# A change to a kernel

A Trainium2 kernel in raw Bass. Each change is traced through the code before it is run; then its result is given, and at the end why.

## The inputs

The reference program's inputs, by name, type and shape:

~~~text
x: float32 [2500, 512]
src: int32 [40000]
dst: int32 [40000]
edge_type_10: int32 [40000]
edge_weight: float32 [40000]
L0_gnn_Wq: float32 [2, 512, 512]
L0_gnn_bq: float32 [2, 512]
L0_gnn_Wk: float32 [2, 512, 512]
L0_gnn_bk: float32 [2, 512]
L0_gnn_Wv: float32 [2, 512, 512]
L0_gnn_bv: float32 [2, 512]
L0_gnn_Ws: float32 [2, 512, 512]
L0_gnn_bs: float32 [2, 512]
L0_gnn_W1: float32 [512, 1024]
L0_gnn_b1: float32 [1024]
L0_gnn_W2: float32 [1024, 512]
L0_gnn_b2: float32 [512]
L0_gnn_ln_g: float32 [512]
L0_gnn_ln_b: float32 [512]
~~~

## The kernel

This version passes the check below. Parts that the changes do not touch are left out, as marked.

~~~python
import concourse.bass as bass
from concourse import mybir
from contextlib import ExitStack
F32 = mybir.dt.float32
F32R = mybir.dt.float32r
U8 = mybir.dt.uint8
BF16 = mybir.dt.bfloat16
I32 = mybir.dt.int32
ALU = mybir.AluOpType
ACT = mybir.ActivationFunctionType
AX = mybir.AxisListType
P = 128
NODES, EDGES, C, HEADS, LAYERS = 2500, 40000, 512, 8, 2
HID = 2 * C
D = C // HEADS
KC = C // P
FC = HID // P
BLOCKS = -(-NODES // P)
ROWS = BLOCKS * P
TPS = 2
# ... lines 21 to 26 left out
SCORE_STEPS = -(-FINE // TPS)
STEPS = SCORE_STEPS
# ... lines 29 to 32 left out
SLOTS = CT * P
HALF = 8
TAIL = SCORE_STEPS % HALF
BODY = 2 * HALF
USES = BODY + 1
HALVES = -(-STEPS // HALF)
# ... lines 39 to 41 left out
RING, V_RING = HALF, BODY
# ... lines 43 to 48 left out
AGG = C + HEADS
XS = 4
# ... lines 51 to 57 left out
GB = 4
GROUPS = BLOCKS // GB
GN = GB * P
ZS = 4
# ... lines 62 to 70 left out
class Phase:
    def __init__(self, nc, stack, tag):
        self.nc, self.stack, self.tag, self.sems = nc, stack, tag, []
    def sb(self, name, shape, dt=F32):
        return self.stack.enter_context(self.nc.sbuf_tensor(f"{self.tag}_{name}", shape, dt))
    def ps(self, name, shape):
        return self.stack.enter_context(self.nc.psum_tensor(f"{self.tag}_{name}", shape, F32))
    def sem(self, name):
        self.sems.append(self.nc.alloc_semaphore(f"{self.tag}_{name}"))
        return self.sems[-1]
# ... lines 81 to 96 left out
        ph = Phase(nc, stack, "const")
# ... lines 98 to 124 left out
        ph = Phase(nc, stack, "keys0")
        KS = 4
        w_k = [ph.sb(f"w_k_{part}", [P, KC, C], F32R) for part in ("hi", "lo")]
# ... lines 128 to 130 left out
        xt = ph.sb("xt", [P, XS, 2, KC, P], F32R)
        k_out = ph.sb("k_out", [P, KS, C])
        raw = ph.sb("raw", [P, 2, KC, C])
        flat_xt = lambda b, part: xt[:, b % XS, part].rearrange("p c n -> p (c n)")
        matrices = (k.Wk, k.Wq, k.Wv, k.Ws)
        split_at = (w_k, k.wq, k.w_v, k.w_skip)
        bias_rows = (k.bq, k.bv, k.bs)
        half = lambda i: slice(i * KC // 2, (i + 1) * KC // 2)
# ... lines 139 to 149 left out
        before, sizes_before = ph.sb("before", [P, BLOCKS, BLOCKS]), ph.sb("sizes_before", [P, 2, BLOCKS, BLOCKS])
# ... lines 151 to 182 left out
        xt_ps = [ph.ps(f"xt_ps{i}", [P, C]) for i in range(2)]
        out_ps = [ph.ps(f"out_ps{i}", [P, C]) for i in range(2)]
        big = ph.ps("big", [P, 3 * 512])
# ... lines 186 to 189 left out
        k_hi, k_lo, w_hi, w_lo = (ph.sem(n) for n in ("k_hi", "k_lo", "w_hi", "w_lo"))
        bias_in, rows_in, rows_hi, rows_split, rows_put = (ph.sem(n) for n in ("bias_in", "rows_in", "rows_hi", "rows_split", "rows_put"))
        x_in = [ph.sem(f"x_in{u}") for u in range(XS)]
        turned, hi_ready, lo_ready, product, out_done = (ph.sem(n) for n in ("turned", "hi_ready", "lo_ready", "product", "out_done"))
# ... lines 194 to 434 left out
                def low_part(b):
                    dve.wait_ge(hi_ready, b + 1)
                    v.tensor_tensor(flat_xt(b, 1), xt_ps[b % 2][:], flat_xt(b, 0).bitcast(F32), ALU.subtract).then_inc(lo_ready, 1)
# ... lines 438 to 630 left out
                def weight_low(i):
                    dve.wait_ge(w_hi, i)
                    v.tensor_tensor(split_at[i][1][:], raw[:, i % 2], split_at[i][0][:].bitcast(F32), ALU.subtract)
# ... lines 634 to 693 left out
def gather_rows(nc, k, pool, table, rows, sources, index, held, first_index, wait_index, asked, arrived, rows_used, used, steps,
                begun=0, unrolled=0):
    n = HALF * TPS
    turns = index.shape[1]
    halves = steps // HALF
    nc.gpsimd.tensor_copy(index[:, 0:held, :], sources[:, 0:held * n].rearrange("p (h n) -> p h n", n=n)).then_inc(first_index, 1)
    pool.wait_ge(first_index, 1)
    def gather_half(half, turn, times, n_steps=HALF):
        wait_index(half, turn, times)
        for s in range(n_steps):
            count = used(turn, times, s)
            if not isinstance(count, int) or count > 0:
                pool.wait_ge(rows_used, count)
            pool.sem_inc(asked, 1)
            for t in range(TPS):
                at = bass.IndirectOffsetOnAxis(ap=index[:, turn, s * TPS + t:s * TPS + t + 1], axis=0)
                nc.gpsimd.indirect_dma_start(rows(turn, times, s)[:, t, :], None, table, at).then_inc(arrived(turn, times, s), 16)
# ... lines 711 to 719 stand in the diff
        gather_half(halves, halves % turns, halves // turns, steps % HALF)
def score(nc, k, layer):
    with ExitStack() as stack:
        ph = Phase(nc, stack, f"score{layer}")
# ... lines 724 to 727 left out
        rows = in_work(RING * TPS * C).rearrange("p (r t n) -> p r t n", t=TPS, n=C)
# ... lines 729 to 731 left out
        if later:
            with ExitStack() as early:
                early.enter_context(nc.sbuf_tensor("score_pad", [P, BLOCKS * 2 * C - 2 * KC * C], F32))
# ... lines 735 to 741 left out
        xt = ph.sb("xt", [P, 2, 2, KC, P], F32R)
# ... lines 743 to 756 left out
        if later:
            w_raw_in = [ph.sem("w_raw_in0"), ph.sem("w_raw_in1")]
            w_hi, w_lo = ph.sem("w_hi"), ph.sem("w_lo")
            matrices, split_at = (k.Wv, k.Ws), (k.w_v, k.w_skip)
# ... lines 761 to 935 left out
                def weight_low(i):
                    dve.wait_ge(w_hi, i + 1)
                    nc.vector.tensor_tensor(split_at[i][1][:], w_raw[:, i], split_at[i][0][:].bitcast(F32), ALU.subtract
                                            ).then_inc(w_lo, 1)
                def body(it, sides, weights=False):
                    for h in range(len(sides)):
                        half = 2 * it + h
                        n = BODY * it + HALF * h
                        ends = len(sides) == 1
                        steps = TAIL if ends else HALF
                        step = None
                        for s in range(steps):
                            before, step = step, dve.snap(n + (s + RING + 1))
                            multiply(step, s, half + 1)
                            if s == 0 and not ends:
                                nc.vector.tensor_copy(index[:, 1 - h, :], sources[:, bass.ds((half + 1) * HALF * TPS, HALF * TPS)]
                                                      ).then_inc(index_ready, 1)
                            if weights and h == 0 and s in (0, 2):
                                weight_low(s // 2)
                            if s > 0:
                                add_up(n + s - 1, before, s - 1)
                            if s == 1 and sides[h][0]:
                                take_skip(half)
                            if s == 3 and sides[h][1]:
                                q_low(half + 1)
                        add_up(n + steps - 1, step, steps - 1)
# ... lines 962 to 993 left out
                def body(it, sides, weights=False):
                    ends = len(sides) == 1
                    for s in range(TAIL if ends else BODY):
                        half = 2 * it + s // HALF
                        n = BODY * it + s
                        if s % HOT_STEPS == HOT_STEPS - 1 and not (ends and s >= TAIL - 2 * HOT_STEPS + 1):
                            ahead = s % HALF // HOT_STEPS + 2
                            act.wait_ge(multiplied, n + RING + 1)
                            one_hot(PAIRS * half + ahead, ahead % LOCALS, ahead % 2, half + ahead // LOCALS + 1)
                        if weights and s == 0:
                            weight_high(1)
                        if s % HALF == 2 and sides[s // HALF][0]:
                            q_hi(half + 1)
                        if s % HALF == (6 if sides[s // HALF][0] else 3) and sides[s // HALF][1]:
                            take_v(half)
# ... lines 1009 to 1015 left out
def last_stage(nc, k, ph):
    c = k.coll
# ... lines 1018 to 1032 stand in the diff
    const_in = ph.sem("const_in")
    y_in, y_ready = [ph.sem("y_in0"), ph.sem("y_in1")], ph.sem("y_ready")
    y_steps = ph.sem("y_res_steps")
    w_hi, w2_lo = ph.sem("w2_hi"), ph.sem("w2_lo")
# ... lines 1037 to 1040 left out
    stored = [ph.sem(f"stored{i}") for i in range(ZS)]
# ... lines 1042 to 1050 left out
    def load_turned(sp, m):
        g, i = m // GB, m % GB
        if i == 0:
            all_stored(sp, g)
            if g >= 2:
                sp.wait_ge(h_product, FC * (g - 1))
        node = node_of(sp, m)
        for part in range(2):
            sp.dma_start(yt[g % 2][part][:, :, i * P:(i + 1) * P].bitcast(F32),
                         k.xt_d[bass.ds(node, P), part * C:(part + 1) * C].rearrange("p (c n) -> p c n", c=KC)
                         ).then_inc(c.yt_in[g % 2], 16)
# ... lines 1062 to 1074 left out
        rows = min(P, NODES - m * P)
# ... lines 1076 to 1081 left out
        for part in range(GB):
# ... lines 1083 to 1130 left out
        marks, roots = [0], [0]
# ... lines 1132 to 1137 left out
        def inverse_root(scale):
            roots[0] += 1
            dve.wait_ge(std_known, roots[0])
            return mark(v.reciprocal(scale[:, 1], scale[:, 0]))
        def moments(b):
            j = b % 2
            after(mark(v.bn_stats(z_stats[:, j], z[:, b % ZS, :])))
            last = v.bn_aggr(z_mean_var[:, j], z_stats[:, j])
            if j == 1:
                last.then_inc(var_known, 1)
# ... lines 1148 to 1199 left out
        at = slice(i * KC, (i + 1) * KC)
        nc.scalar.activation(w2[0][:, at], c.w2_raw[:, at], ACT.Copy).then_inc(w_hi, 1)
    def scalar(act, last_block):
        roots = [0]
# ... lines 1204 to 1225 left out
    def tensor(pe, turn_last):
# ... lines 1227 to 1239 left out
        def result(g, i):
# ... lines 1241 to 1244 left out
            for f in range(FC):
                if i == 0:
                    pe.wait_ge(h_split, FC * g + f + 1)
                    if g == 0 and f % KC == 0:
                        pe.wait_ge(w2_lo, f // KC + 1)
# ... lines 1250 to 1259 left out
    mlp = Shared()
    mlp.sync, mlp.gpsimd, mlp.vector, mlp.scalar, mlp.tensor = sync, gpsimd, vector, scalar, tensor
    mlp.load_turned, mlp.w2_high = load_turned, w2_high
    return mlp
def soften_collect(nc, k, layer, scored):
# ... lines 1265 to 1270 stand in the diff
            with ExitStack() as early:
                k.h = [early.enter_context(nc.sbuf_tensor(f"mlp_h_{part}", [P, FC, GN], F32R)) for part in ("hi", "lo")]
        seeds = [ph.sb(f"seeds{i}", [1, HEADS, CHUNKS]) for i in range(2)]
# ... lines 1274 to 1278 left out
        with ExitStack() as early:
            others = [early.enter_context(nc.sbuf_tensor(f"coll{layer}_others{i}", [P, SLOTS], BF16)) for i in range(2)]
        hot = ph.sb("hot", [P, HOTS, HOT_STEPS * TPS, P])
        ev = ph.sb("ev", [P, EVS, TPS, AGG])
# ... lines 1283 to 1289 stand in the diff
        inv = ph.sb("inv", [P, HEADS])
        with ExitStack() as early:
            fwd, bwd = (early.enter_context(nc.sbuf_tensor(f"coll{layer}_{n}", [P, SLOTS], F32)) for n in ("fwd", "bwd"))
        if more:
            w_k = [ph.sb(f"w_k_{part}", [P, KC, C], F32R) for part in ("hi", "lo")]
            with ExitStack() as once:
                raw = once.enter_context(nc.sbuf_tensor("coll_raw", [P, 2, KC // 2, C], F32))
                rows_raw = once.enter_context(nc.sbuf_tensor("coll_rows_raw", [BIASES, C], F32))
                rows_hi, rows_lo = (once.enter_context(nc.sbuf_tensor(f"coll_rows_{part}", [BIASES, C], F32R)) for part in ("hi", "lo"))
            xt = ph.sb("xt", [P, 2, 2, KC, P], F32R)
            x, skip = ph.sb("x", [P, C]), ph.sb("skip", [P, C])
            k_out = ph.sb("k_out", [P, 2, C])
            half_rows = lambda i: slice(i * KC // 2, (i + 1) * KC // 2)
            matrices, split_at = (k.Wk, k.Wq), (w_k, k.wq)
            bias_rows = (k.bq, k.bv, k.bs, k.bk)
        else:
            of_order, place_19 = [ph.sb(f"of_order{i}", [1, BLOCKS]) for i in range(3)], ph.sb("place_19", [1, 1])
            order_mod = ph.sb("order_mod", [1, BLOCKS], I32)
# ... lines 1308 to 1320 stand in the diff
        big, small, cols = flat_banks[:, 0:6 * 512], banks[:, 6, 0:2 * P], banks[:, 6, 2 * P:2 * P + 2]
        n_sums = 2
# ... lines 1323 to 1328 left out
        out_ps, xt_ps = [banks[:, 4, :], banks[:, 5, :]], banks[:, 6, :]
        e_ps = banks[:, 7, 0:2 * HALF * TPS * HEADS].rearrange("p (u t h) -> p u t h", u=2, h=HEADS)
        iota_ps = banks[:, 7, 512 - P:512]
        inv_ps = banks[:, 7, 2 * HALF * TPS * HEADS:2 * HALF * TPS * HEADS + HEADS]
# ... lines 1333 to 1337 left out
        less_max, raised, back, steps = ph.sem("less_max"), ph.sem("raised"), ph.sem("back"), ph.sem("steps")
# ... lines 1339 to 1345 left out
        hot_ready, ev_dve, ev_act = ph.sem("hot_ready"), ph.sem("ev_dve"), ph.sem("ev_act")
# ... lines 1347 to 1349 left out
        if more:
            raw_in = [ph.sem("raw_in0"), ph.sem("raw_in1")]
            w_hi, w_lo = ph.sem("w_hi"), ph.sem("w_lo")
# ... lines 1353 to 1355 left out
        else:
            raw_in, w2_in = [ph.sem("raw_in0"), ph.sem("raw_in1")], ph.sem("w2_in")
            w_hi, w_lo, columns_in = ph.sem("w_hi"), ph.sem("w_lo"), ph.sem("columns_in")
# ... lines 1359 to 1365 stand in the diff
        xt_stored = [ph.sem(f"xt_stored{u}") for u in range(2)]
# ... lines 1367 to 1391 stand in the diff
            if in_head(n):
                i = n - V_RING
                return k.wq[i // 2][:, i % 2 * TPS:(i % 2 + 1) * TPS, :].bitcast(F32)
# ... lines 1395 to 1402 stand in the diff
        def steps_by(j, lone):
            pure = (j + 1) * (TILES - lone) // (BLOCKS * TPS)
# ... lines 1405 to 1418 left out
        def wait_from(eng, sem, count):
            if not isinstance(count, int) or count > 0:
                eng.wait_ge(sem, count)
        def node_block(eng, j):
# ... lines 1423 to 1429 stand in the diff
            k.coll.all_taken, k.coll.w1_split, k.coll.all_weighed = (e_taken, HALVES), (w_lo, KC), (ev_dve, weighed_by(STEPS - 1))
            mlp = last_stage(nc, k, ph)
        with nc.Block(no_gpsimd_drain=more) as block:
            @block.gpsimd
            def _(pool):
                def gathered(turn, times, s):
                    return (2 * V_RING * times if isinstance(times, int) else LATE) + HALF * turn + s
                def weighed(turn, times, s):
# ... lines 1438 to 1441 left out
                    return 2 * USES * times + weighed_by(slot_before(LATE + n) - LATE)
                gather_rows(nc, k, pool, k.v_d, lambda turn, times, s: slot_rows(gathered(turn, times, s)), k.step_src[:], index, TURNS - 1,
# ... lines 1444 to 1449 stand in the diff
                n = HALF * TPS
                for i in range(2):
                    sp.dma_start(others[i][:], k.others_d[i]).then_inc(others_in, 16)
                def load(half, turn):
                    sp.dma_start(index[:, turn, :], k.step_src[:, bass.ds(half * n, n)]).then_inc(index_in[turn], 16)
                def load_when_free(half, turn, times=None):
                    count = USES + uses_before(turn - (TURNS - 1))
                    sp.wait_ge(ev_dve, count if times is None else 2 * USES * times + count)
                    load(half, turn % TURNS)
                def load_raw(m, i):
                    w = matrices[m][layer + 1].rearrange("(c p) n -> p c n", p=P)
                    sp.dma_start(raw[:, i], w[:, half_rows(i)]).then_inc(raw_in[i], 16)
                def first_node(j):
                    return sp.snap(node_block(sp, j) * P)
                def load_skip(j):
                    node = first_node(j)
                    wait_from(sp, x_ready, j)
                    sp.dma_start(skip[:], k.skip_d[layer][bass.ds(node, P), :]).then_inc(skip_in, 16)
                def store_xt(j, u):
                    node = first_node(j)
                    sp.wait_ge(lo_ready, j + 2)
                    sp.dma_start(k.xt_d[bass.ds(node, P), :], xt[:, u].rearrange("p a c n -> p (a c n)").bitcast(F32)
                                 ).then_inc(xt_stored[u], 16)
# ... lines 1473 to 1489 left out
                if not more:
                    def load_w1(i):
                        sp.dma_start(w1_raw[:, i], k.W1[i * P:(i + 1) * P, :]).then_inc(raw_in[i % 2], 16)
                    def store_n(j):
                        node = first_node(j)
                        sp.wait_ge(n_ready, j + 1)
                        sp.dma_start(k.y_d[bass.ds(node, P), :], n_rows[:]).then_inc(n_stored, 16)
                    def norms_in(half, turn, times=None):
                        if times is not None:
                            load_when_free(half + (TURNS - 1), turn + TURNS - 1, times)
                        elif half + TURNS - 1 < HALVES:
                            load_when_free(half + TURNS - 1, half + TURNS - 1)
                        store_xt(half - (READY + 2), turn % 2)
                        store_n(half - (READY + 1))
# ... lines 1504 to 1511 stand in the diff
                        sp.dma_start(b1[:], k.b1.rearrange("(c p) -> p c", p=P)).then_inc(columns_in, 16)
# ... lines 1513 to 1515 left out
                    load_skip(1)
# ... lines 1517 to 1533 stand in the diff
                    store_n(BLOCKS - 1)
                    store_xt(BLOCKS - 1, 1)
                    mlp.sync(sp)
                else:
# ... lines 1538 to 1543 left out
                    for i in range(2):
                        sp.wait_ge(w_lo, i + 1)
                        load_raw(1, i)
                    sp.wait_ge(rows_split, 1)
                    for i in range(BIASES):
                        for part, at in ((rows_hi, 32 * i), (rows_lo, 32 * i + 1)):
                            sp.dma_start(k.bias[at:at + 1, :].bitcast(F32), part[i:i + 1, :].bitcast(F32)).then_inc(rows_put, 16)
# ... lines 1551 to 1570 left out
            def _(pe):
# ... lines 1572 to 1579 left out
                nc.tensor.matmul(small[0:1, P:2 * P], bwd[:, 0:1], k.ident[:], start=True, stop=True).then_inc(ends_turned, 1)
# ... lines 1581 to 1586 left out
                for n in range(QUARTS + 1):
# ... lines 1588 to 1594 stand in the diff
                        if n > 4:
# ... lines 1596 to 1599 left out
                def turn(j):
                    if more:
                        pe.wait_ge(x_ready, j + 1)
                    else:
                        pe.wait_ge(n_ready, j + 1)
# ... lines 1605 to 1612 stand in the diff
                            pe.wait_ge(lo_ready, j + 2)
# ... lines 1614 to 1618 left out
                def body(it, turns, products, n_steps=BODY):
                    for s in range(n_steps):
                        h = s // HALF
                        if s % HOT_STEPS == 0:
                            pe.wait_ge(hot_ready, BODY // HOT_STEPS * it + s // HOT_STEPS + 1)
                        step = pe.snap(USES * it + (s + 2 + USES))
                        pe.wait_ge(ev_dve, step)
# ... lines 1626 to 1640 left out
                        if products[h]:
# ... lines 1642 to 1649 stand in the diff
                    with pe.Fori(2, LOOPS) as it:
# ... lines 1651 to 1665 left out
            def _(dve):
# ... lines 1667 to 1721 left out
                def weigh(n, s, times, half):
                    if s % HALF == 0:
                        dve.wait_ge(e_placed, half + 1)
                    fixed = isinstance(n, int)
                    at = n if fixed else STEADY + s
                    if in_head(at):
# ... lines 1728 to 1734 stand in the diff
                        slot_rows(at).rearrange("p t (h d) -> p t h d", d=D),
                        e_ps[:, s // HALF, s % HALF * TPS:(s % HALF + 1) * TPS, :].unsqueeze(3).to_broadcast([P, TPS, HEADS, D]),
                        ALU.mult).then_inc(ev_dve, 2 if s == 0 else 1)
                def block_sums(node_block):
                    return k.work[:, bass.ds(node_block * AGG, AGG)]
                def add(it, u, own):
                    at = block_sums(own).rearrange("p (b n) -> p b n", b=2)
                    dve.wait_ge(summed, USES * it + (u + EVS + 1))
                    dve.wait_ge(added, USES * it + (u + USES + n_sums))
# ... lines 1744 to 1756 stand in the diff
                def assemble(j, own, part):
                    sums_at, total = (block_sums(own)[:, at] for at in (slice(0, C), slice(C, AGG)))
# ... lines 1759 to 1765 stand in the diff
                        v.tensor_tensor(x[:].rearrange("p (h d) -> p h d", h=HEADS), sums_at.rearrange("p (h d) -> p h d", h=HEADS),
                                        inv_ps.unsqueeze(2).to_broadcast([P, HEADS, D]), ALU.mult).then_inc(x_steps, 1)
                    else:
                        dve.wait_ge(x_steps, 3 * j + 3)
                        dve.wait_ge(skip_in, 16 * (j + 1))
                        v.tensor_tensor(x[:], x[:], skip[:], ALU.add).then_inc(x_ready, 1)
                def low_part(j, u):
                    dve.wait_ge(hi_ready, j + 1)
                    v.tensor_tensor(flat_xt(u, 1), xt_ps, flat_xt(u, 0).bitcast(F32), ALU.subtract).then_inc(lo_ready, 1)
                def moments(j, part):
                    if part == 0:
# ... lines 1777 to 1782 stand in the diff
                    v.reciprocal(y_scale[:, 1:2], y_scale[:, 0:1]).then_inc(root_known, 1)
                    dve.wait_ge(root_known, j + 1)
                    v.scalar_tensor_tensor(y_scale[:, 2:3], mean_var[:, 0:1], -1.0, y_scale[:, 1:2], ALU.mult, ALU.mult
                                           ).then_inc(scale_known, 1)
                def order_of_last_stage():
# ... lines 1788 to 1798 left out
                    v.tensor_copy(order_mod[:], up[:]).then_inc(order_known, 1)
                dve.sem_inc(summed, EVS)
                dve.sem_inc(added, USES + n_sums)
                dve.sem_inc(lo_ready, 1)
# ... lines 1803 to 1810 left out
                weigh(0, 0, 1, 0)
# ... lines 1812 to 1818 stand in the diff
                        h, at = s // HALF, s % HALF
                        if not (last and s >= n_steps - 2):
                            weigh(n + 2, (s + 2) % BODY, it + (s + 2) // V_RING + 1, 2 * it + (s + 2) // HALF)
                        if at == 0:
                            owners = eight_values(nc, mybir.EngineType.DVE, k.block_row, n, BLOCKS - 1)
                        if s == 0:
                            add(it, 0, owners[0])
# ... lines 1826 to 1839 stand in the diff
                            j = 2 * it + h - READY
                            if at == 1:
# ... lines 1842 to 1867 stand in the diff
                    own = node_block(dve, j)
# ... lines 1869 to 1875 stand in the diff
                    low_part(j, 1)
                    mlp.vector(dve)
                else:
# ... lines 1879 to 1884 left out
                    dve.wait_ge(added, USES * LOOPS + LAST_STEPS + 1 + USES + n_sums)
                    own = node_block(dve, j)
                    for part in range(3):
                        assemble(j, own, part)
                    low_part(j, 1)
            @block.scalar
            def _(act):
# ... lines 1892 to 1914 left out
                def one_hot(pair, it, s):
# ... lines 1916 to 1924 left out
                    nc.scalar.activation(hot[:, slot], hot[:, slot], ACT.Relu, bias=k.ones[:, 0:1], scale=-1.0).then_inc(hot_ready, 1)
                def weight_high(m, i):
                    act.wait_ge(raw_in[i], 16 * (m + 1))
# ... lines 1928 to 1934 stand in the diff
                    nc.scalar.activation(rows_hi[:], rows_raw[:], ACT.Copy).then_inc(rows_high, 1)
                def high_part(j, u, stored):
# ... lines 1937 to 1939 left out
                    else:
# ... lines 1941 to 1946 stand in the diff
                def normalise(j):
                    act.wait_ge(scale_known, j + 1)
                    wait_from(act, x_turned, j)
                    wait_from(act, n_stored, 16 * j)
                    nc.scalar.activation(n_rows[:], x[:], ACT.Identity, bias=y_scale[:, 2:3], scale=y_scale[:, 1:2]).then_inc(n_ready, 1)
                def gain_and_shift(j):
# ... lines 1953 to 1956 left out
                    last.then_inc(gained, 1)
                def take_k(j, u, stored):
# ... lines 1959 to 1965 stand in the diff
                        half = 2 * it + h
# ... lines 1967 to 1985 left out
                        if not more and weights and s in (7, 9, 11, 13):
# ... lines 1987 to 1997 stand in the diff
                        if takes[h] and at == 2:
                            take_k(half - (READY + 2), (h + READY) % 2, 16 * (it - 2))
# ... lines 2000 to 2004 left out
                none = (False, False)
                act.wait_ge(hot_ready, HOTS - 1)
                if not more:
                    both = (True, True)
# ... lines 2009 to 2019 stand in the diff
                    root(j - 1)
# ... lines 2021 to 2047 left out
def graph_attention(nc, x, src, dst, Wq, bq, Wk, bk, Wv, bv, Ws, bs, W1, b1, W2, b2, ln_g, ln_b, out):
# ... lines 2049 to 2051 left out
    k.W1, k.b1, k.W2, k.b2, k.ln_g, k.ln_b = W1, b1, W2, b2, ln_g, ln_b
# ... lines 2053 to 2059 left out
    with ExitStack() as stack:
        ph = Phase(nc, stack, "all")
        k.ident, k.iota_row, k.ones = (ph.sb(n, [P, P]) for n in ("ident", "iota_row", "ones"))
        k.iota_col, k.eps = ph.sb("iota_col", [P, 1]), ph.sb("eps", [P, 1])
        with ExitStack() as early:
            k.yt_second = [early.enter_context(nc.sbuf_tensor(f"mlp_yt_{part}", [P, KC, GN], F32R)) for part in ("hi", "lo")]
        k.work = ph.sb("work", [P, BLOCKS * AGG])
        build_constants(nc, k)
        with ExitStack() as graph:
# ... lines 2069 to 2071 left out
            k.block_row, k.score_row = (gr.sb(n, [1, LISTED], I32) for n in ("block_row", "score_row"))
            k.mixed_block, k.mixed_score = (gr.sb(n, [1, MIXED], I32) for n in ("mixed_block", "mixed_score"))
# ... lines 2074 to 2079 stand in the diff
            k.v_in = [gr.sem(f"v_in{i}") for i in range(V_RING)]
            k.marks_out, k.fresh_in = gr.sem("marks_out"), gr.sem("fresh_in")
# ... lines 2082 to 2087 left out
                    k.w_v, k.w_skip = ([of_layer.sb(f"{n}_{part}", [P, KC, C], F32R) for part in ("hi", "lo")]
                                       for n in ("w_v", "w_skip"))
# ... lines 2090 to 2114 left out
~~~

## The check

Each version is built for the chip and then run in the instruction-level simulator with its race detector on. The run must end, and the outputs must be finite and agree with the reference within bounds. A version can fail by a data race, a semaphore race, a deadlock, NaN or inf, wrong values, a read of memory that it has not written, or a refusal by the build. The simulator fills memory that was never written with NaN and refuses most reads of bytes that still belong to an earlier tile.

## Change 1, to the kernel above

~~~diff
--- before.py
+++ after.py
@@ -711,9 +711,10 @@
     for times in range(unrolled):
         for turn in range(begun if times == 0 else 0, turns):
             gather_half(turns * times + turn, turn, times)
-    with pool.Fori(unrolled, halves // turns) as it:
-        for turn in range(turns):
-            gather_half(turns * it + turn, turn, it)
+    if unrolled < halves // turns:
+        with pool.Fori(unrolled, halves // turns) as it:
+            for turn in range(turns):
+                gather_half(turns * it + turn, turn, it)
     for turn in range(halves % turns):
         gather_half(halves // turns * turns + turn, turn, halves // turns)
     if steps % HALF:
@@ -1018,15 +1019,14 @@
     work = k.work[:]
     edge = k.edge[:].rearrange("p s h -> p (s h)")
     half = KC * GN
-    yt = [[w[:].rearrange("p c n -> p (c n)").rearrange("p (c n) -> p c n", n=GN) for w in c.yt_first],
-          [w[:] for w in k.yt_second]]
+    yt = [[w[:] for w in c.yt_first], [w[:] for w in k.yt_second]]
     y = work[:, 2 * half:4 * half].rearrange("p (u i n) -> p u i n", u=2, i=GB)
     enc = work[:, 4 * half:5 * half].rearrange("p (i n) -> p i n", i=GB)
     assert 5 * half <= BLOCKS * AGG and half == GB * C
     h_all = edge[:, 0:2 * GN].rearrange("p (u n) -> p u n", u=2)
     gain, shift, b2 = (edge[:, 2 * GN + i * C:2 * GN + (i + 1) * C] for i in range(3))
     h_hi, h_lo = k.h
-    z = c.xt[:].rearrange("p u a c n -> p (u a c n)").bitcast(F32).rearrange("p (i n) -> p i n", i=ZS)
+    z = c.z[:]
     z_stats, z_mean_var, z_scale = c.z_small
     w1, w2 = c.w1, c.w2
     h_ps, z_ps = [c.banks[:, 4 + i, :] for i in range(2)], [c.banks[:, i, :] for i in range(2)]
@@ -1265,6 +1265,14 @@
     more = layer + 1 < LAYERS
     with ExitStack() as stack:
         ph = Phase(nc, stack, f"coll{layer}")
+        if not more:
+            with ExitStack() as early:
+                early.enter_context(nc.sbuf_tensor("mlp_slots_14_15", [P, 2, TPS, C], F32))
+                w2_hi = early.enter_context(nc.sbuf_tensor("mlp_w2_hi", [P, FC, C], F32R))
+                with ExitStack() as once:
+                    w2_raw = once.enter_context(nc.sbuf_tensor("mlp_w2_raw", [P, FC, C], F32))
+                w2 = [w2_hi, early.enter_context(nc.sbuf_tensor("mlp_w2_lo", [P, FC, C], F32R))]
+                yt_first = [early.enter_context(nc.sbuf_tensor(f"mlp_yt_first_{part}", [P, KC, GN], F32R)) for part in ("hi", "lo")]
         ph.sb("rows_room", [P, V_RING, TPS, C])
         rows = k.v_ring
         if not more:
@@ -1283,7 +1291,7 @@
         e_now = ph.sb("e_now", [P, 2, HALF * TPS, HEADS])
         assert HOTS * HOT_STEPS * TPS * P + EVS * TPS * AGG + 2 * HALF * TPS * HEADS >= 2 * SLOTS
         local_now = ph.sb("local_now", [P, TILES])
-        minus_ident = ph.sb("minus_ident", [P, P])
+        minus_ident = ph.sb("minus_ident", [P, P], F32R)
         if not more:
             ph.sb("beside_h", [P, C])
         order_up = ph.sb("order_up", [1, BLOCKS], I32)
@@ -1308,13 +1316,11 @@
             y_stats, mean_var, y_scale = ph.sb("y_stats", [P, 6]), ph.sb("mean_var", [P, 2]), ph.sb("y_scale", [P, 3])
             columns, b1 = ph.sb("columns", [P, 2, KC]), ph.sb("b1", [P, FC])
             z_small = [ph.sb(n, [P, 2, w]) for n, w in (("z_stats", 6), ("z_mean_var", 2), ("z_scale", 2))]
-            w2_raw = ph.sb("w2_raw", [P, FC, C])
-            w1_raw = w2_raw[:].rearrange("p f n -> p (f n)").rearrange("p (i n) -> p i n", n=HID)
+            w1, w1_raw = [ph.sb("w1_hi", [P, KC, HID], F32R), k.w1_lo], k.w1_raw
+            with ExitStack() as early:
+                mlp_z = early.enter_context(nc.sbuf_tensor("mlp_z", [P, ZS, C], F32))
             xt = ph.sb("xt", [P, 2, 2, KC, P], F32R)
             x, skip, n_rows = ph.sb("x", [P, C]), ph.sb("skip", [P, C]), ph.sb("n_rows", [P, C])
-            slots = lambda i: rows[:, 4 * i:4 * (i + 1)].rearrange("p s t n -> p (s t n)").bitcast(F32R)
-            w2, w1 = ([slots(2 * m + i).rearrange("p (c n) -> p c n", n=n) for i in range(2)] for m, n in ((0, C), (1, HID)))
-            yt_first = k.wq
         flat_xt = lambda u, part: xt[:, u, part].rearrange("p c n -> p (c n)")
         banks = ph.ps("banks", [P, 8, 512])
         flat_banks = banks[:].rearrange("p b n -> p (b n)")
@@ -1359,7 +1365,7 @@
             order_steps, order_known = ph.sem("order_steps"), ph.sem("order_known")
             y_steps, var_known, std_known = ph.sem("y_steps"), ph.sem("var_known"), ph.sem("std_known")
             root_known, scale_known = ph.sem("root_known"), ph.sem("scale_known")
-            n_ready, n_stored, gained = ph.sem("n_ready"), ph.sem("n_stored"), ph.sem("gained")
+            n_ready, n_stored, gained, less_high = ph.sem("n_ready"), ph.sem("n_stored"), ph.sem("gained"), ph.sem("less_high")
             yt_in = [ph.sem("yt_in0"), ph.sem("yt_in1")]
         skip_in, x_steps, x_ready, x_turned = (ph.sem(n) for n in ("skip_in", "x_steps", "x_ready", "x_turned"))
         hi_ready, lo_ready = ph.sem("hi_ready"), ph.sem("lo_ready")
@@ -1367,25 +1373,23 @@
         LOOPS = STEPS // BODY
         LAST_STEPS = STEPS % BODY
         HEAD = 0 if more else 4
-        SWITCH = V_RING + HEAD + 3 * V_RING
         def in_head(n):
             return V_RING <= n < V_RING + HEAD
         def slot_of(n):
             if n < V_RING:
                 return n
-            return (n - HEAD) % (V_RING if more or n < SWITCH else HALF)
+            return (n - HEAD) % V_RING
+        assert more or [slot_of(STEPS - i) for i in (16, 13, 12, 9, 8, 5)] == [2, 5, 6, 9, 10, 13]
         def use_of(n):
             if n < V_RING:
                 return 1
-            if more or n < SWITCH:
-                return (n - HEAD) // V_RING + 1
-            return (SWITCH - HEAD) // V_RING + (n - SWITCH) // HALF + 1
+            return (n - HEAD) // V_RING + 1
         def slot_before(n):
             if n < V_RING + HEAD:
                 return -1
             if n < 2 * V_RING + HEAD:
                 return n - V_RING - HEAD
-            return n - (V_RING if more or n < SWITCH + HALF else HALF)
+            return n - V_RING
         def weighed_by(n):
             return USES + USES * (n // BODY) + n % BODY + 2
         def slot_rows(n):
@@ -1395,8 +1399,8 @@
             return rows[:, slot_of(n)]
         def arrival(n):
             return head_in[n - V_RING] if in_head(n) else k.v_in[slot_of(n)]
-        STEADY = BODY * (2 if more else -(-SWITCH // BODY))
-        UNROLLED = 1 if more else -(-(SWITCH + HALF) // (2 * V_RING))
+        STEADY = BODY * 2
+        UNROLLED = 1 if more else 2
         LATE = 2 * V_RING * UNROLLED
         READY = 2
         assert HALVES == 2 * LOOPS + 1 == BLOCKS - 1 + READY and LAST_STEPS < HALF and LAST_STEPS % HOT_STEPS == 0
@@ -1423,7 +1427,7 @@
             return eng.value_load(order_up[0:1, bass.ds(j, 1)], min_val=0, max_val=BLOCKS - 1)
         if not more:
             k.coll = Shared()
-            k.coll.banks, k.coll.xt, k.coll.w1, k.coll.w2, k.coll.w2_raw, k.coll.b1 = banks, xt, w1, w2, w2_raw, b1
+            k.coll.banks, k.coll.z, k.coll.w1, k.coll.w2, k.coll.w2_raw, k.coll.b1 = banks, mlp_z, w1, w2, w2_raw, b1
             k.coll.z_small, k.coll.order_mod, k.coll.yt_first, k.coll.yt_in = z_small, order_mod, yt_first, yt_in
             k.coll.w2_in, k.coll.xt_stored, k.coll.n_stored, k.coll.x_ready = w2_in, xt_stored, n_stored, x_ready
             k.coll.all_added = (added, USES * LOOPS + LAST_STEPS + 1 + USES + n_sums)
@@ -1444,6 +1448,9 @@
                             first_index, lambda half, turn, times: pool.wait_ge(index_in[turn], 16 * (times + 1)), asked,
                             lambda turn, times, s: arrival(gathered(turn, times, s)), ev_dve, weighed, STEPS, 1, UNROLLED)
                 if not more:
+                    for i in range(KC):
+                        pool.wait_ge(w_hi, i + 1)
+                        nc.gpsimd.tensor_tensor(w1[1][:, i], w1_raw[:, i], w1[0][:, i].bitcast(F32), ALU.subtract).then_inc(w_lo, 1)
                     mlp.gpsimd(pool)
             @block.sync
             def _(sp):
@@ -1504,8 +1511,6 @@
                         load_skip(half - (READY - 1))
                     sp.wait_ge(e_act, BY_ACT)
                     sp.wait_ge(e_dve, QUARTS - BY_ACT)
-                    for i in range(KC):
-                        load_w1(i)
                     with nc.allow_non_contiguous_dma(reason="a few hundred elements"):
                         for i, a in enumerate((k.ln_g, k.ln_b)):
                             sp.dma_start(columns[:, i], a.rearrange("(c p) -> p c", p=P)).then_inc(columns_in, 16)
@@ -1517,17 +1522,23 @@
                     load_when_free(6, 6)
                     store_n(0)
                     load_skip(2)
+                    sp.wait_ge(ev_dve, weighed_by(V_RING + HEAD - 1))
+                    for i in range(KC):
+                        load_w1(i)
                     with sp.Fori(1, 4) as it:
                         for turn in range(4):
                             norms_in(4 * it + turn, turn, it)
-                    sp.wait_ge(w_lo, KC)
+                    sp.wait_ge(order_known, 1)
+                    for half in range(16, HALVES - 1):
+                        norms_in(half, half)
+                    sp.wait_ge(ev_dve, weighed_by(STEPS - 13))
+                    for i in range(GB):
+                        mlp.load_turned(sp, i)
+                    store_xt(HALVES - 1 - (READY + 2), 0)
+                    store_n(HALVES - 1 - (READY + 1))
+                    sp.wait_ge(ev_dve, weighed_by(STEPS - 9))
                     sp.dma_start(w2_raw[:], k.W2.rearrange("(c p) n -> p c n", p=P)).then_inc(w2_in, 16)
-                    sp.wait_ge(order_known, 1)
-                    sp.wait_ge(ev_dve, weighed_by(V_RING + HEAD - 1))
-                    for half in range(16, HALVES):
-                        norms_in(half, half)
-                        if half < 16 + GB:
-                            mlp.load_turned(sp, half - 16)
+                    load_skip(HALVES - 1 - (READY - 1))
                     store_xt(BLOCKS - 3, 1)
                     store_n(BLOCKS - 2)
                     store_xt(BLOCKS - 2, 0)
@@ -1588,7 +1599,7 @@
                     if n < QUARTS:
                         at = slice(n * QUART * P, min((n + 1) * QUART, CT) * P)
                         pe.wait_ge(max_known, n + 1)
-                        nc.tensor.matmul(big[:, at], minus_ident[:], bwd[:, at], start=False, stop=True, skip_group_check=True).then_inc(less_max, 1)
+                        nc.tensor.matmul(big[:, at], minus_ident[:].bitcast(F32), bwd[:, at], start=False, stop=True, skip_group_check=True).then_inc(less_max, 1)
                     if n > 0:
                         g = (n - 1) * QUART
                         pe.wait_ge(raised, n)
@@ -1605,8 +1616,12 @@
                     pe.wait_ge(lo_ready, j + 1)
                     source = x if more else n_rows
                     for c in range(KC):
-                        last = nc.tensor.transpose(xt_ps[:, c * P:(c + 1) * P], source[:, c * P:(c + 1) * P], k.ident[:])
+                        last = nc.tensor.matmul(xt_ps[:, c * P:(c + 1) * P], source[:, c * P:(c + 1) * P], k.ident[:], is_transpose=True,
+                                                start=c == 0, stop=True, skip_group_check=True)
                     last.then_inc(x_turned, 1)
+                def less_high_part(j, u):
+                    pe.wait_ge(hi_ready, j + 1)
+                    nc.tensor.matmul(xt_ps, minus_ident[:], flat_xt(u, 0), start=False, stop=True, skip_group_check=True).then_inc(less_high, 1)
                 def key_product(j, u, items):
                     for i in items:
                         if i == 0:
@@ -1642,8 +1657,10 @@
                             each = 2 if n_steps == BODY else -(-SIDE // n_steps)
                             key_product(2 * it + h - (READY + 1), (h + READY + 1) % 2,
                                         range(each * (s % HALF), min(each * (s % HALF) + each, SIDE)))
-                        if turns[h] and s % HALF == (5 if more else 2):
+                        if turns[h] and s % HALF == (5 if more else 3):
                             turn(2 * it + h - READY - (not more))
+                        if not more and turns[h] and s % HALF == 7:
+                            less_high_part(2 * it + h - (READY + 1), (h + READY + 1) % 2)
                 if not more:
                     body(0, (False, False), (False, False))
                     body(1, (False, True), (False, False))
@@ -1728,7 +1745,7 @@
                         dve.wait_ge(head_in[at - V_RING], 16 * TPS)
                     else:
                         slot = slot_of(at)
-                        uses = use_of(at) if fixed else (1 if more else 2) * (times - 1) + use_of(at) - (1 if more else 2) * (STEADY // BODY)
+                        uses = use_of(at) if fixed else times - 1 + use_of(at) - STEADY // BODY
                         dve.wait_ge(k.v_in[slot], 16 * TPS * (gathered_before[slot] + uses))
                     nc.vector.tensor_tensor(
                         ev[:, s % EVS, :, 0:C].rearrange("p t (h d) -> p t h d", d=D),
@@ -1744,13 +1761,8 @@
                     nc.vector.tensor_tensor(at, at, sums[sum_slots[u]], ALU.add).then_inc(added, 1)
                 def weight_low(m, i):
                     dve.wait_ge(w_hi, 2 * m + i + 1)
-                    if more:
-                        hi, lo = (part[:, half_rows(i)] for part in split_at[m])
-                        source = raw[:, i]
-                    else:
-                        hi, lo = (part[:, 2 * m + i] for part in w1)
-                        source = w1_raw[:, 2 * m + i]
-                    v.tensor_tensor(lo, source, hi.bitcast(F32), ALU.subtract).then_inc(w_lo, 1)
+                    hi, lo = (part[:, half_rows(i)] for part in split_at[m])
+                    v.tensor_tensor(lo, raw[:, i], hi.bitcast(F32), ALU.subtract).then_inc(w_lo, 1)
                 def rows_low():
                     dve.wait_ge(rows_high, 1)
                     v.tensor_tensor(rows_lo[:], rows_raw[:], rows_hi[:].bitcast(F32), ALU.subtract).then_inc(rows_split, 1)
@@ -1759,7 +1771,7 @@
                     if part == 0:
                         v.tensor_scalar(inv[:], total, 1e-16, None, ALU.add).then_inc(x_steps, 1)
                         dve.wait_ge(x_steps, 3 * j + 1)
-                        v.reciprocal(inv_ps, inv[:]).then_inc(x_steps, 1)
+                        v.reciprocal(inv_ps if more or isinstance(j, int) and j == BLOCKS - 1 else inv[:], inv[:]).then_inc(x_steps, 1)
                     elif part == 1:
                         dve.wait_ge(x_steps, 3 * j + 2)
                         wait_from(dve, x_turned if more else n_ready, j)
@@ -1777,6 +1789,7 @@
                         dve.wait_ge(x_ready, j + 1)
                         v.bn_stats(y_stats[:], x[:]).then_inc(y_steps, 1)
                     else:
+                        dve.wait_ge(y_steps, j + 1)
                         v.bn_aggr(mean_var[:], y_stats[:]).then_inc(var_known, 1)
                 def inverse_root(j):
                     dve.wait_ge(std_known, j + 1)
@@ -1812,7 +1825,7 @@
                 weigh(1, 1, 1, 0)
                 for pair in range(2, HOTS - 1):
                     one_hot(pair, pair)
-                def body(it, blocks, weights, n_steps=BODY, lows=(False, False)):
+                def body(it, blocks, weights, n_steps=BODY, roots=(False, False)):
                     last = n_steps < BODY
                     for s in range(n_steps):
                         n = BODY * it + s
@@ -1826,14 +1839,10 @@
                             add(it, 1, dve.value_load(k.mixed_block[0:1, bass.ds(it, 1)], min_val=0, max_val=BLOCKS - 1))
                         else:
                             add(it, s + 1, owners[at])
-                        if not more and blocks[h] and at == 5:
-                            dve.wait_ge(y_steps, 2 * it + h - READY + 1)
                         if at == 5 and not last:
                             place_e(2 * it + h + 1, 1 - h)
                         if more and weights and at in (2, 4):
                             weight_low(h, at // 2 - 1)
-                        if not more and weights and h == 1 and at % 2 == 0:
-                            weight_low(at // 4, at // 2 % 2)
                         if more and weights and s == 6:
                             rows_low()
                         if blocks[h]:
@@ -1842,26 +1851,25 @@
                                 dve.wait_ge(added, USES * it + (uses_before(h) + USES + n_sums))
                                 own = node_block(dve, j)
                                 assemble(j, own, 0)
-                            if at in (2, 3):
+                            if more and at in (2, 3):
                                 assemble(j, own, at - 1)
                             if more and (at == 7 or s == n_steps - 1):
                                 low_part(j, (h + READY) % 2)
-                            if not more and at in (4, 5):
-                                moments(j, at - 4)
-                            if not more and at == 7:
-                                inverse_root(j)
-                        if lows[h] and at == 7:
-                            low_part(2 * it + h - (READY + 1), (h + READY + 1) % 2)
+                            if not more and at == 4:
+                                assemble(j, own, 2)
+                            if not more and at in (5, 6):
+                                moments(j, at - 5)
+                        if roots[h] and at == 0:
+                            inverse_root(2 * it + h - (READY + 1))
                 if not more:
                     body(0, (False, False), False)
                     order_of_last_stage()
                     body(1, (True, True), False, BODY, (False, True))
-                    for it in range(2, STEADY // BODY):
-                        body(it, (True, True), it == STEADY // BODY - 1, BODY, (True, True))
-                    with dve.Fori(STEADY // BODY, LOOPS) as it:
+                    for it in range(2, LOOPS):
                         body(it, (True, True), False, BODY, (True, True))
-                    body(LOOPS, (True,), False, LAST_STEPS)
+                    body(LOOPS, (True,), False, LAST_STEPS, (True,))
                     j = BLOCKS - 1
+                    moments(j - 1, 1)
                     low_part(j - 2, 1)
                     inverse_root(j - 1)
                     dve.wait_ge(added, USES * LOOPS + LAST_STEPS + 1 + USES + n_sums)
@@ -1869,7 +1877,6 @@
                     for part in range(3):
                         assemble(j, own, part)
                     moments(j, 0)
-                    dve.wait_ge(y_steps, j + 1)
                     moments(j, 1)
                     low_part(j - 1, 0)
                     inverse_root(j)
@@ -1928,7 +1935,6 @@
                     if more:
                         nc.scalar.activation(split_at[m][0][:, half_rows(i)], raw[:, i], ACT.Copy).then_inc(w_hi, 1)
                     else:
-                        act.wait_ge(ev_dve, weighed_by(SWITCH - 1))
                         nc.scalar.activation(w1[0][:, 2 * m + i], w1_raw[:, 2 * m + i], ACT.Copy).then_inc(w_hi, 1)
                 def rows_up():
                     act.wait_ge(rows_in, 16 * BIASES)
@@ -1941,6 +1947,17 @@
                         act.wait_ge(gained, j + 1)
                     wait_from(act, xt_stored[u], stored)
                     nc.scalar.activation(flat_xt(u, 0), xt_ps, ACT.Copy).then_inc(hi_ready, 1)
+                def scaled(j, own, part):
+                    act.wait_ge(x_steps, 3 * j + 2)
+                    wait_from(act, n_ready, j)
+                    for h in range(part * HEADS // 2, (part + 1) * HEADS // 2):
+                        at = slice(h * D, (h + 1) * D)
+                        last = nc.scalar.activation(x[:, at], k.work[:, bass.ds(own * AGG, AGG)][:, at], ACT.Identity, scale=inv[:, h:h + 1])
+                    if part == 1:
+                        last.then_inc(x_steps, 1)
+                def low_part(j, u):
+                    act.wait_ge(less_high, j + 1)
+                    nc.scalar.activation(flat_xt(u, 1), xt_ps, ACT.Copy).then_inc(lo_ready, 1)
                 def root(j):
                     act.wait_ge(var_known, j + 1)
                     nc.scalar.activation(y_scale[:, 0:1], mean_var[:, 1:2], ACT.Sqrt, bias=k.eps[:, 0:1]).then_inc(std_known, 1)
@@ -1959,7 +1976,7 @@
                     act.wait_ge(product, j + 1)
                     wait_from(act, k_stored[u], stored)
                     nc.scalar.activation(k_out[:, u, :], out_ps[u], ACT.Copy).then_inc(k_taken, 1)
-                def body(it, highs, takes, weights, n_steps=BODY, roots=(False, False)):
+                def body(it, highs, takes, weights, n_steps=BODY, roots=(False, False), lows=(False, False)):
                     last = n_steps < BODY
                     for s in range(n_steps):
                         h, at = s // HALF, s % HALF
@@ -1987,11 +2004,17 @@
                             weight_high((s - 7) // 4, (s - 7) // 2 % 2)
                         if more and weights and s == 5:
                             rows_up()
-                        if not more and highs[h] and at == 0:
+                        if not more and highs[h] and at == 1:
                             normalise(half - (READY + 1))
-                        if not more and highs[h] and at == 5:
+                        if lows[h] and at == 2:
+                            low_part(half - (READY + 2), h % 2)
+                        if roots[h] and at == 2:
+                            own = node_block(act, half - READY)
+                        if roots[h] and at in (2, 3):
+                            scaled(half - READY, own, at - 2)
+                        if not more and highs[h] and at == (5 if last else 6):
                             gain_and_shift(half - (READY + 1))
-                        if roots[h] and at == 6:
+                        if roots[h] and at == 7:
                             root(half - READY)
                         if highs[h] and at == (0 if more else 6):
                             high_part(half - (READY + 1), (h + READY + 1) % 2, 16 * (it - 2 + h))
@@ -2009,11 +2032,11 @@
                     body(0, none, none, False)
                     act.wait_ge(columns_in, 16 * 3)
                     body(1, (False, True), none, False, BODY, both)
-                    for it in range(2, STEADY // BODY):
-                        body(it, both, none, it == STEADY // BODY - 1, BODY, both)
-                    with act.Fori(STEADY // BODY, LOOPS) as it:
-                        body(it, both, none, False, BODY, both)
-                    body(LOOPS, (True,), none, False, LAST_STEPS)
+                    body(2, both, none, False, BODY, both, both)
+                    with act.Fori(3, LOOPS - 1) as it:
+                        body(it, both, none, False, BODY, both, both)
+                    body(LOOPS - 1, both, none, True, BODY, both, both)
+                    body(LOOPS, (True,), none, False, LAST_STEPS, (True,), (True,))
                     j = BLOCKS - 1
                     stored = 16 * (BLOCKS // 2 - 1)
                     high_part(j - 2, 1, stored - 16)
@@ -2074,6 +2097,10 @@
             k.order_row = gr.sb("order_row", [1, BLOCKS], I32)
             k.link_f, k.link_b, k.seed_f, k.seed_b = (gr.sb(n, [1, HEADS, CHUNKS], BF16)
                                                       for n in ("link_f", "link_b", "seed_f", "seed_b"))
+            with ExitStack() as early:
+                k.w1_raw = early.enter_context(nc.sbuf_tensor("w1_raw", [P, KC, HID], F32))
+            with ExitStack() as early:
+                k.w1_lo = early.enter_context(nc.sbuf_tensor("w1_lo", [P, KC, HID], F32R))
             k.wq = [gr.sb(f"wq_{part}", [P, KC, C], F32R) for part in ("hi", "lo")]
             k.bias = gr.sb("bias", [P, C], F32R)
             k.k_in = [gr.sem(f"k_in{i}") for i in range(RING)]
~~~

### Trace

1. The hunks, in order.
   - `gather_rows`: the Fori is guarded by `unrolled < halves // turns`.
   - `last_stage`: `yt` and `z` take direct tiles.
   - `soften_collect` allocation: early aliases over the row ring (`w2_hi`, `w2_raw`, `w2_lo`, `yt_first`), `minus_ident` in F32R, a private `w1_hi`, and `mlp_z` over `xt`.
   - A new semaphore `less_high`. Ring arithmetic stays at 16 slots. `STEADY` is 32 and `UNROLLED` is 2.
   - gpsimd makes `w1_lo`. SP loads w1, yt and w2 at new points.
   - PE: transposes with one start, and a new `less_high_part` into `xt_ps`.
   - DVE: fully unrolled, with less of the assembly.
   - ACT: `scaled`, `low_part`, and new placing of the root and gain work.
   - Graph allocation: `w1_raw` and `w1_lo` over `wq`.

2. Constants. BLOCKS = 20 and READY = 2 give HALVES = 21 and LOOPS = 10. The new assert asks `slot_of(STEPS - 16) == 2`. With STEPS = 166, (150-4)%16 = 2, and LAST_STEPS = 6. So the last body runs at = 0..5.

3. Gather ring. TURNS is 4, so `halves // turns` = 5 and the Fori is (2, 5), not empty. LATE = 64. At times = 2, n = 0, `slot_before(64)` is 48. The register form gives 34*2 + `weighed_by(-16)` = 68+2 = 70, and the direct form gives 17+51+2 = 70. The slot period of 16 divides 32. The tail half uses times = 5, giving steps 160..165. The counts agree.

4. DVE arrival waits. Every `n` in DVE's `not more` branch is now a Python int, so `use_of` is exact: slot 0 is used at n = 0 (use 1) and n = 20 (use 2). The register branch is unused here.

5. Ring aliases. A slot is 2*512*4 = 4096 B. The pad takes 2 slots, `w2_hi` 4, `w2_raw`/`w2_lo` 4, and each `yt_first` part 2. Is the order downward from slot 15? The name `mlp_slots_14_15` and the waits suggest so: `w2_hi` on 10-13, raw/lo on 6-9, yt on 2-5. yt waits for `weighed_by(STEPS - 13)`, step 153, slot 5. w2 waits for step 157, slot 9. No later gather reaches those slots, since 150+16 = 166. `w2_hi` needs the weighing of step 161. The line in `w2_high` that waits is left out, but `all_weighed` is still handed over.

6. In-place w2. `w2_raw` and `w2_lo` share 16384 B with one layout, so each element is read and replaced at its own address. ACT has read the piece before `w_hi` rises.

7. w1. `w1_raw` is 16384 B, as are both `wq` parts together (2*8192), which hold head rows 16..19. SP waits for `weighed_by(V_RING + HEAD - 1)` before `load_w1`, and DVE waited for the arrivals first. ACT's `weight_high` runs in body 9 at s = 7, 9, 11, 13, covering pieces 0..3. gpsimd waits `w_hi >= i + 1`, then writes `w1_lo` over raw elementwise. All operands are in SBUF, legal for gpsimd. PE consumes `w_lo >= KC`. Two loads share each `raw_in`, and the Trainium skill's DMA page warns that an intermediate count may be filled by a later DMA. The loads are issued after step 19 is weighed, the first use is around step 151, and the issue pattern and the `raw_in` waits are otherwise the old ones. This remains a possible report.

8. `xt_ps` accumulation. The first transpose has start=True, which clears the bank. The next three overwrite clear bits. The skill's PSUM page says an fp32 transpose sets the bits and that ACT writes leave them alone. So after the ACT gain, the start=False matmul of `-I` and hi adds onto the gained value, giving x - hi. `high_part` raises `hi_ready` to j+1, PE waits for it, and ACT `low_part` waits `less_high >= j + 1`. Bank 6 is never touched by two engines unordered.

9. Schedule, half H = 10. ACT: normalise(7) at 1, low(6) at 2, scaled(8) at 2-3, gain and high(7) at 6, root(8) at 7. PE: turn(7) at 3, less_high(7) at 7. DVE: inverse_root(7) at 0, assemble(8) at 1 and 4, moments(8) at 5 and 6. Is there a cycle? DVE at 0 waits for root(7) from half 9, which waits for moments(7) at DVE 6. ACT low(6) waits for PE at 7 of half 9, which waits for high(6) at ACT 6. Turn(7) waits for normalise at 1 and low at 2, and DVE at 4 waits for ACT at 3. Every arrow goes backward.

10. First trips. Half 2: scaled(0) and root(0). Half 3: inverse_root(0), normalise(0), turn(0) with `lo_ready >= 1` from the initial increment, high(0), less_high(0). Half 4: ACT low(0), `lo_ready` = 2, since body 2 passes `lows`.

11. Last trip, half 20: ACT low(16), normalise(17), scaled(18) and gain at 5; PE turn(17). Positions 6 and 7 do not run, so high(17) and root(18) are in the ACT tail. DVE's tail has moments(18,1), then low(17), which subtracts directly since no less_high(17) ran. `lo_ready` incremented by two engines is ordered: DVE low(17) needs `hi_ready` 18, hence turn(17), hence `lo_ready` 18.

12. `x_steps` has DVE, DVE, ACT increments. Part 2 waits for 3j+3 before DVE can begin j+1, so they are ordered, and `inv` cannot be overwritten while ACT reads it. `x` is rewritten only after `n_ready >= j`. For j = 19 DVE does everything, through `inv_ps`. `y_scale[:, 1:3]` of j is written after `std_known` j+1, issued after scaled(j) waited for normalise(j-1).

13. ACT now reads `k.work` at the own block. DVE's wait on `added` and the `x_steps` chain order the earlier adds. Could a later add touch that block while ACT reads? Pure owners have moved on. The filling of `mixed_block` is left out, so a padding add cannot be excluded. The writer of `order_up` is left out too. ACT reads it in half 2, well after the prologue.

14. SP tail. norms_in covers halves 16..19, then store_xt(16), store_n(17) and load_skip(19) replace half 20. All four yt loads need early blocks. No wait there depends on a later SP action. The old `w_lo` wait guarded w2 over w1 raw, which no longer share bytes.

15. Space. The old `w2_raw` of 16384 B is replaced by `w1_hi` of the same size. `mlp_z` is 4*512*4 = 8192 B, equal to `xt`. The early aliases total 14 slots, below 16.

16. Weighed together, no printed line gives a certain fault. The riskiest new access is the accumulation in `xt_ps`, closed by `pe.wait_ge(hi_ready, j + 1)` and `act.wait_ge(less_high, j + 1)`. The leftover risk is a race on `k.work` or in the hidden waits. A pass is forecast.

Verdict before the run: it passes the check (chance of passing: 70 in 100).

### Result

The version failed with a data race.

~~~text
RaceCondition: Single-core race (core 0)
WRITE(mlp_yt_first_hi) without proper synchronization with prior op READ(v_ring1) which is DVE instruction #2021, but this WRITE is only synchronized with DVE instructions through #2020. The current op is SDMA packets on HWDGE queue of SP (qSPDynamicHW) engines 0,1,2,3,4,5,6,7,8,9,10,11,12,13,14,15 (#566 on engine 0).
Prior Instruction I-20419 : DVE TensorTensor wait:S[graph_v_in11]>=640 out=[dt.float32@coll1_ev_set+3120:[[4160, 128], [520, 2], [1, 512]]] in=[dt.float32@v_ring1_set+11264:[[16384, 128], [1, 1024]], dt.float32@coll1_banks_set+3824:[[4096, 128], [1, 16], [0, 64]]] op=AluOpType.mult  update:S[coll1_ev_dve]++1
Current Instruction I-14308 :  SP DMACopy out=[dt.float32@mlp_yt_first_hi_set:[[2048, 128], [512, 4], [1, 128]], R64[SP_bcreg0_lo:SP_bcreg0_hi]] in=[dt.float32@x_turned_set:R[SP_tmp_14306][[1024, 128], [128, 4], [1, 128]], R64[SP_bcreg0_lo:SP_bcreg0_hi]] queue=qSPDynamicHW mode=Copy oob_is_err=True cce_op=AluOpType.bypass single_packet=False ant_dge_precooked=True  update:S[coll1_yt_in0]+=16
~~~

## Trying a fix

The message sets SP's DMA into `mlp_yt_first_hi` against a DVE read of `v_ring1` at element 11264. A slot holds TPS * C = 1024 elements, so that is slot 11. The banks offset is 3824 = 3584 + 128 + 112, so s = 15: `weigh` of step 159. SP's wait before `load_turned` ends at step 153; `norms_in(19, 19)` carries it only through x_ready of block 17, just before that read. Step 5 put yt on slots 2-5 by counting down. The kernel allocates upward: `yt_second`, taken at the start of `k.work`, must miss `y` at 2 * half. So the new aliases are pad 0-1, `w2_hi` 2-5, `w2_raw`/`w2_lo` 6-9, `yt_first` 10-13, against the assert's order. The repair must put yt on 2-5 and `w2_hi` on 10-13. Reordering the allocations does this; a later SP wait would delay the yt loads.

~~~diff
--- before.py
+++ after.py
@@ -1268,10 +1268,10 @@
         if not more:
             with ExitStack() as early:
-                early.enter_context(nc.sbuf_tensor("mlp_slots_14_15", [P, 2, TPS, C], F32))
-                w2_hi = early.enter_context(nc.sbuf_tensor("mlp_w2_hi", [P, FC, C], F32R))
+                early.enter_context(nc.sbuf_tensor("mlp_slots_0_1", [P, 2, TPS, C], F32))
+                yt_first = [early.enter_context(nc.sbuf_tensor(f"mlp_yt_first_{part}", [P, KC, GN], F32R)) for part in ("hi", "lo")]
                 with ExitStack() as once:
                     w2_raw = once.enter_context(nc.sbuf_tensor("mlp_w2_raw", [P, FC, C], F32))
-                w2 = [w2_hi, early.enter_context(nc.sbuf_tensor("mlp_w2_lo", [P, FC, C], F32R))]
-                yt_first = [early.enter_context(nc.sbuf_tensor(f"mlp_yt_first_{part}", [P, KC, GN], F32R)) for part in ("hi", "lo")]
+                w2_lo = early.enter_context(nc.sbuf_tensor("mlp_w2_lo", [P, FC, C], F32R))
+                w2 = [early.enter_context(nc.sbuf_tensor("mlp_w2_hi", [P, FC, C], F32R)), w2_lo]
         ph.sb("rows_room", [P, V_RING, TPS, C])
         rows = k.v_ring
~~~

Now yt lies on slots 2-5, last weighed at step 153, and `w2_raw`/`w2_lo` on 6-9, last weighed at step 157: exactly the steps SP waits for. `w2_hi` on 10-13 needs step 161, likely covered by the `all_weighed` wait in left-out lines. The total stays at 14 of 16 slots and no count changes. The main risk is a second fault later in the tail, such as the new ACT reads or the last stage, which the stopped run had not reached. Chance of passing: 77 in 100.

The patched version passed the check.

The pass confirms upward placement and the reordering cures the fault; it was not run on a chip. It adds no wait and keeps the change whole. "The repair must put yt on 2-5 and `w2_hi` on 10-13" is too strong: a wait for `weighed_by(STEPS - 5)` before `load_turned` would order the failing layout too. That `w2_hi` is covered by `all_weighed` rests on left-out lines.

## Why change 1 failed

An SP load into bytes that also hold ring slots needs a wait, direct or through a chain of waits, that reaches the last weighing of each slot it covers. The allocation order, the sizes and the direction fix those slots, not the names. Before the change, `yt_first` was `k.wq`, whose head rows SP knew to be free through `weighed_by(V_RING + HEAD - 1)`.

A chip could be harmed. Turned x can replace V rows before DVE reads them, since DMA and DVE are ordered only by semaphores, as the Trainium skill's DMA page and overview say.

The trace in hindsight. Step 5 went wrong. It asked "Is the order downward from slot 15?" and closed the question with "The name `mlp_slots_14_15` and the waits suggest so". A tile's name places nothing, and the waits were the very thing under test.

The placement had to come from the order of the `enter_context` calls and the allocator's direction, set against `rows[:, slot_of(n)]`, where slot 0 is the low end. The unchanged pair `k.yt_second` and `y` showed that direction.

The claim that `w2_hi` needs the weighing of step 161 falls with it for the failing version, where that tile is free after step 153; it holds for the patched version. Step 15 added up 14 slots but never their positions, and step 16 named the `xt_ps` accumulation as the riskiest access. Its sentence that no printed line gives a certain fault was false: the order of the allocations, the direction that `k.yt_second` shows and SP's wait for `weighed_by(STEPS - 13)` are all printed.

The residual worries of steps 7 and 13, the shared `raw_in` and ACT's read of `k.work`, stand unchanged in the patched version, and the check did not object to them there. That settles nothing for a chip.

To carry over. When early allocations alias a ring, work out each tile's slots from the allocation order, the sizes and the direction, never from its name. Then compare the last use of every covered slot with what the waits before the first write reach, directly or through a chain.
